# Slot schedule of the output projection and of the last value stage, with the zero-row test done in two halves of the heads

A Trainium2 kernel in raw Bass, reviewed for correctness before it was run.

## The reference

~~~python
import numpy as np
import jax
import jax.numpy as jnp
def _softmax(x, axis=-1):
    return jax.nn.softmax(x, axis=axis)
def _gelu(x):
    return jax.nn.gelu(x, approximate=True)
def _silu(x):
    return jax.nn.silu(x)
def _sigmoid(x):
    return jax.nn.sigmoid(x)
def _layernorm(x, axis=-1, eps=1e-05):
    m = jnp.mean(x, axis=axis, keepdims=True)
    v = jnp.var(x, axis=axis, keepdims=True)
    return (x - m) / jnp.sqrt(v + eps)
def _scatter_add(tgt, idx, src, axis=0):
    return tgt.at[idx].add(src)
def _segment_sum(src, seg, n):
    return jax.ops.segment_sum(src, seg, n)
kernel_name = 'mk_adj_resnorm_d1_adj_r2_861bd2'
def setup_inputs(seed: int=0):
    np.random.seed(seed)
    _w = jnp.asarray
    def _rec_inputs():
        import jax
        import jax.numpy as jnp
        _gk = jax.random.key(seed)
        x = -0.0001538 + 1 * jax.random.normal(jax.random.fold_in(_gk, 1), (64, 128, 384), jnp.float32)
        _a = jax.random.bernoulli(jax.random.fold_in(_gk, 2), 0.015625, (64, 128, 128))
        _a = jnp.logical_or(_a, jnp.swapaxes(_a, -1, -2))
        _a = jnp.logical_or(_a, jnp.eye(128, dtype=bool))
        _af = _a.astype(jnp.float32)
        _af = _af * jax.random.uniform(jax.random.fold_in(_gk, 3), (64, 128, 128), jnp.float32, 0.05, 4.42607)
        adj = _af
        return (x, adj)
    x, adj = _rec_inputs()
    def _L0_gnn_setup():
        import jax, jax.numpy as jnp
        import numpy as np
        NUM_HEADS = 12
        HIDDEN = 384
        HEAD = HIDDEN // NUM_HEADS
        B, N = (16, 256)
        key = jax.random.key(seed)
        ks = jax.random.split(key, 9)
        s = 0.02
        return {'x': jax.random.normal(ks[0], (B, N, HIDDEN), jnp.float32), 'spatial_encoding': jax.random.normal(ks[1], (B, N, N), jnp.float32), 'edge_encoding': jax.random.normal(ks[2], (B, N, N), jnp.float32), 'Wq': jax.random.normal(ks[3], (HIDDEN, HIDDEN), jnp.float32) * s, 'Wk': jax.random.normal(ks[4], (HIDDEN, HIDDEN), jnp.float32) * s, 'Wv': jax.random.normal(ks[5], (HIDDEN, HIDDEN), jnp.float32) * s, 'bv': jax.random.normal(ks[6], (HIDDEN,), jnp.float32) * s, 'Wo': jax.random.normal(ks[7], (HIDDEN, HIDDEN), jnp.float32) * s, 'bo': jax.random.normal(ks[8], (HIDDEN,), jnp.float32) * s}
    _L0_gnn_all = _L0_gnn_setup()
    _L0_gnn_in = {k: v for k, v in _L0_gnn_all.items() if k in ('Wq', 'Wk', 'Wv', 'bv', 'Wo', 'bo')}
    del _L0_gnn_all
    return {'x': x, 'adj': adj, 'L0_gnn_Wq': _L0_gnn_in['Wq'], 'L0_gnn_Wk': _L0_gnn_in['Wk'], 'L0_gnn_Wv': _L0_gnn_in['Wv'], 'L0_gnn_bv': _L0_gnn_in['bv'], 'L0_gnn_Wo': _L0_gnn_in['Wo'], 'L0_gnn_bo': _L0_gnn_in['bo']}
def reference(x, adj, L0_gnn_Wq, L0_gnn_Wk, L0_gnn_Wv, L0_gnn_bv, L0_gnn_Wo, L0_gnn_bo):
    import jax
    import jax.numpy as jnp
    def _L0_gnn_ref(x, spatial_encoding, edge_encoding, Wq, Wk, Wv, bv, Wo, bo):
        import jax, jax.numpy as jnp
        import numpy as np
        NUM_HEADS = 12
        HIDDEN = 384
        HEAD = HIDDEN // NUM_HEADS
        B, N = (16, 256)
        b, n, h = x.shape
        scale = jnp.asarray(HIDDEN, x.dtype) ** (-0.5)
        q = (x @ Wq.T).reshape(b, n, NUM_HEADS, HEAD)
        k = (x @ Wk.T).reshape(b, n, NUM_HEADS, HEAD)
        v = (x @ Wv.T + bv).reshape(b, n, NUM_HEADS, HEAD)
        bias = (spatial_encoding + edge_encoding)[:, None]
        scores = jnp.einsum('bqhd,bkhd->bhqk', q, k) * scale + bias
        row_nonzero = jnp.any(scores != 0, axis=-1, keepdims=True)
        scores = jnp.where(row_nonzero, scores, -jnp.inf)
        p = jax.nn.softmax(scores, axis=-1)
        p = jnp.nan_to_num(p)
        out = jnp.einsum('bhqk,bkhd->bqhd', p, v).reshape(b, n, h)
        return out @ Wo.T + bo
    x = _layernorm(x + _L0_gnn_ref(x, adj, adj, L0_gnn_Wq, L0_gnn_Wk, L0_gnn_Wv, L0_gnn_bv, L0_gnn_Wo, L0_gnn_bo), axis=-1)
    return x
_drawn_inputs = setup_inputs
def setup_inputs(seed=0):
    import zlib
    import numpy as np
    out = dict(_drawn_inputs(seed))
    spreads = {}
    factors = {'L0_gnn_Wq': 8.0, 'L0_gnn_Wk': 8.0, 'L0_gnn_bv': 6.292, 'L0_gnn_bo': 2.988}
    for name, (base, spread) in spreads.items():
        noise = np.random.default_rng([zlib.crc32(name.encode()), seed]).standard_normal(out[name].shape)
        drawn = base * np.exp(spread * noise) if base else spread * noise
        out[name] = jnp.asarray(drawn.astype(out[name].dtype))
    for name, factor in factors.items():
        out[name] = (out[name] * factor).astype(out[name].dtype)
    return out
~~~

## The kernel before

This version passed the check below.

~~~python
from contextlib import ExitStack
import concourse.bass as bass
from concourse import mybir
FP32 = mybir.dt.float32
FP32R = mybir.dt.float32r
ALU = mybir.AluOpType
ACT = mybir.ActivationFunctionType
AX = mybir.AxisListType
def graph_attention_layernorm(nc, x, adj, wq, wk, wv, bv, wo, bo, out):
    GRAPHS, N, C = x.shape
    HEADS = 12
    D = C // HEADS
    P = 128
    CK = C // P
    QUAD = 4
    TOK = QUAD * N
    QUADS = GRAPHS // QUAD
    PAIRS = QUADS // 2
    RG = P // D
    HB = HEADS // RG
    DV = D + 1
    SCALE = float(C) ** -0.5
    EPS = 1e-5
    NEG_INIT = 3.0e38
    x_quads = x.rearrange("(q g) p c -> q p g c", g=QUAD)
    adj_quads = adj.rearrange("(q g) p k -> q p g k", g=QUAD)
    STAGES = [("x", 0), ("x", 1), ("x", 2), ("q", 0), ("k", 0), ("q", 1), ("k", 1), ("v", 0), ("v", 1),
              ("q", 2), ("k", 2), ("v", 2), ("v", 3)]
    FILL = [[[0, 1, "turn"], [2, "out"], [3], [4]], [[5, "turn"], [6], ["out"], [7]],
            [[8, "turn"], [9], ["out"], [10]], [[11, "turn"], [12], ["out"], []]]
    NS = len(STAGES)
    WARM_UP = [("x", c) for c in range(CK)] + [("w", c) for c in range(2 * CK)] + \
        [s for s in STAGES if s[0] in "qk"] + [("w", c) for c in range(2 * CK, 3 * CK)] + \
        [s for s in STAGES if s[0] == "v"] + [("w", c) for c in range(3 * CK, 4 * CK)]
    with ExitStack() as ctx:
        def sb(name, shape, dt=FP32):
            return ctx.enter_context(nc.sbuf_tensor(name, shape, dt))
        def ps(name):
            return ctx.enter_context(nc.psum_tensor(name, [P, 512], FP32))
        def sem(name):
            return ctx.enter_context(nc.semaphore(name))
        ident = sb("ident", [P, P])
        w_nat = sb("w_nat", [P, 4, CK, C])
        w_hi = sb("w_hi", [P, 4, CK, C], FP32R)
        w_lo = sb("w_lo", [P, 4, CK, C], FP32R)
        bv_row = sb("bv_row", [P, C])
        bo_row = sb("bo_row", [P, C])
        x_sb = [sb(f"x_sb{n}", [P, QUAD, C]) for n in range(2)]
        adj_sb = [sb(f"adj_sb{n}", [P, QUAD, N]) for n in range(2)]
        adj2 = [sb(f"adj2_{n}", [P, QUAD, N]) for n in range(2)]
        xb = [sb(f"xb{n}", [P, QUAD, C]) for n in range(2)]
        xT_hi = sb("xT_hi", [P, CK, TOK], FP32R)
        xT_lo = sb("xT_lo", [P, CK, TOK], FP32R)
        qT = [sb(f"qT{n}", [P, CK, TOK]) for n in range(2)]
        kT = [sb(f"kT{n}", [P, CK, TOK]) for n in range(2)]
        v_sb = [sb(f"v_sb{n}", [P, QUAD, HEADS, DV]) for n in range(2)]
        neg_scores = [sb(f"neg_scores{n}", [P, HEADS, N]) for n in range(2)]
        probs = [sb(f"probs{n}", [P, HEADS, N]) for n in range(2)]
        probsT = [sb(f"probsT{n}", [P, HB, N]) for n in range(2)]
        neg_max = [sb(f"neg_max{n}", [P, HEADS]) for n in range(2)]
        neg_min = sb("neg_min", [P, HEADS])
        extent = [sb(f"extent{n}", [P, HEADS]) for n in range(2)]
        recip = sb("recip", [P, HEADS])
        weight = sb("weight", [P, HEADS])
        o_sb = sb("o_sb", [P, C])
        oT_hi = sb("oT_hi", [P, CK, N], FP32R)
        oT_lo = sb("oT_lo", [P, CK, N], FP32R)
        z_sb = [sb(f"z_sb{n}", [P, C]) for n in range(2)]
        bn = sb("bn", [P, 6])
        mean_var = [sb(f"mean_var{n}", [P, 2]) for n in range(2)]
        minus_half = sb("minus_half", [P, 1])
        var_eps = sb("var_eps", [P, 1])
        rstd = sb("rstd", [P, 1])
        shift = sb("shift", [P, 1])
        y_out = [sb(f"y_out{n}", [P, C]) for n in range(2)]
        ps_scores = [ps(f"ps_scores{n}") for n in range(2)]
        ps_probsT = [ps(f"ps_probsT{n}") for n in range(2)]
        ps_proj = [ps(f"ps_proj{n}") for n in range(2)]
        ps_o = ps("ps_o")
        ps_y = ps("ps_y")
        w_loaded = [sem(f"w_loaded{n}") for n in range(4)]
        b_loaded = sem("b_loaded")
        x_loaded = [sem(f"x_loaded{n}") for n in range(2)]
        adj_loaded = [sem(f"adj_loaded{n}") for n in range(2)]
        stored = [sem(f"stored{n}") for n in range(2)]
        consts_set = sem("consts_set")
        w_turned = sem("w_turned")
        w_high = sem("w_high")
        w_split = sem("w_split")
        x_turned = sem("x_turned")
        x_high = sem("x_high")
        x_split = sem("x_split")
        qk_ready = sem("qk_ready")
        qk_done = sem("qk_done")
        v_ready = sem("v_ready")
        v_done = sem("v_done")
        adj_doubled = sem("adj_doubled")
        xb_done = sem("xb_done")
        scores_ready = sem("scores_ready")
        biased = sem("biased")
        probs_done = sem("probs_done")
        p_turned = sem("p_turned")
        pT_done = sem("pT_done")
        o_ready = sem("o_ready")
        min_done = sem("min_done")
        extent_done = sem("extent_done")
        recip_done = sem("recip_done")
        weight_done = sem("weight_done")
        o_done = sem("o_done")
        o_turned = sem("o_turned")
        o_high = sem("o_high")
        o_split = sem("o_split")
        y_ready = sem("y_ready")
        z_done = sem("z_done")
        bn_done = sem("bn_done")
        stats_done = sem("stats_done")
        eps_done = sem("eps_done")
        rstd_done = sem("rstd_done")
        shift_done = sem("shift_done")
        passed = sem("passed")
        normed = sem("normed")
        block = ctx.enter_context(nc.Block())
        def wait(eng, s, n):
            if not isinstance(n, int) or n > 0:
                eng.wait_ge(s, n)
        def stand(eng):
            eng.sem_inc(passed, 1)
        banks = [*ps_proj, *ps_scores, *ps_probsT, ps_o, ps_y]
        def stage_done(k, q):
            return left_bank(*STAGES[k], q) if k >= 0 else left_bank(*STAGES[k + NS], q - 1)
        def left_bank(kind, c, q):
            if kind == "w":
                return w_split, c + 1
            if kind == "x":
                return x_split, 3 * q + c + 1
            if kind == "v":
                return v_done, QUAD * q + c + 1
            return qk_done, 6 * q + 2 * c + (2 if kind == "k" else 1)
        def bank_of(k, parity):
            return ps_proj[(NS * parity + k) % 2]
        def run(eng, slot, tail):
            def pair(i, first, last):
                for parity in range(2):
                    q = 2 * i + parity
                    for g in range(QUAD):
                        j = parity * QUAD + g
                        slot(2 * QUAD * i + j, g, q, parity, True, not first or j >= 1, not first or j >= 2,
                             not last or parity == 0, not last)
            pair(0, True, False)
            with eng.Fori(1, PAIRS - 1) as i:
                pair(i, False, False)
            pair(PAIRS - 1, False, True)
            if tail:
                slot(GRAPHS, 0, QUADS, 0, False, True, True, False, False)
                slot(GRAPHS + 1, 1, QUADS, 0, False, False, True, False, False)
        @block.sync
        def _(sp):
            def load(q, parity):
                sp.dma_start(x_sb[parity][:, :, :], x_quads[q]).then_inc(x_loaded[parity], 16)
                sp.dma_start(adj_sb[parity][:, :, :], adj_quads[q]).then_inc(adj_loaded[parity], 16)
            load(0, 0)
            weights = [w.rearrange("(t p) c -> p t c", p=P) for w in (wq, wk, wv, wo)]
            for n in range(2):
                sp.dma_start(w_nat[:, n, :, :], weights[n]).then_inc(w_loaded[n], 16)
            for row, b in ((bv_row, bv), (bo_row, bo)):
                sp.dma_start(row[:, :], b.rearrange("(a c) -> a c", a=1).to_broadcast([P, C])).then_inc(b_loaded, 16)
            for n in range(2, 4):
                sp.dma_start(w_nat[:, n, :, :], weights[n]).then_inc(w_loaded[n], 16)
            load(1, 1)
            def slot(G, g, Q, parity, new, old, older, ahead, ahead2):
                if g == 0 and ahead2:
                    wait(sp, x_turned, CK * (Q + 1))
                    stand(sp)
                    wait(sp, xb_done, QUAD * (Q + 1))
                    stand(sp)
                    wait(sp, adj_doubled, Q + 1)
                    stand(sp)
                    load(Q + 2, parity)
                if older:
                    wait(sp, normed, G - 1)
                    stand(sp)
                    sp.dma_start(out[G - 2], y_out[g % 2][:, :]).then_inc(stored[g % 2], 16)
            run(sp, slot, True)
            for n in range(2):
                sp.wait_ge(stored[n], 16 * GRAPHS // 2)
        @block.gpsimd
        def _(pool):
            pool.memset(ident[:, :], 0.0).then_inc(consts_set, 1)
            pool.wait_ge(consts_set, 1)
            pool.affine_select(out=ident[:, :], in_=ident[:, :], compare_op=ALU.not_equal, fill=1.0, base=0,
                               pattern=[[-1, P]], channel_multiplier=1).then_inc(consts_set, 1)
            pool.memset(minus_half[:, :], -0.5).then_inc(consts_set, 1)
            for n in range(2):
                pool.memset(v_sb[n][:, :, :, D:DV], 1.0).then_inc(consts_set, 1)
            pool.wait_ge(consts_set, 5)
            pool.wait_ge(b_loaded, 32)
            def double_adj(q, parity, loads):
                wait(pool, adj_loaded[parity], 16 * loads)
                wait(pool, biased, RG * QUAD * (q - 1))
                pool.tensor_tensor(adj2[parity][:, :, :], adj_sb[parity][:, :, :], adj_sb[parity][:, :, :],
                                   ALU.add).then_inc(adj_doubled, 1)
            def add_bo(G, g, parity, loads):
                wait(pool, x_loaded[parity], 16 * loads)
                wait(pool, z_done, G - 2 * QUAD + 1)
                pool.tensor_tensor(xb[parity][:, g, :], x_sb[parity][:, g, :], bo_row[:, :],
                                   ALU.add).then_inc(xb_done, 1)
            double_adj(0, 0, 1)
            for g in range(QUAD):
                add_bo(g, g, 0, 1)
            def normalise(G, n, stores):
                wait(pool, stats_done, G + 1)
                stand(pool)
                pool.tensor_scalar(var_eps[:, :], mean_var[n][:, 1:2], 1.0, EPS, ALU.mult, ALU.add)\
                    .then_inc(eps_done, 1)
                wait(pool, eps_done, G + 1)
                pool.tensor_tensor(rstd[:, :], var_eps[:, :], minus_half[:, :], ALU.pow).then_inc(rstd_done, 1)
                wait(pool, rstd_done, G + 1)
                stand(pool)
                pool.tensor_scalar(shift[:, :], mean_var[n][:, 0:1], -1.0, rstd[:, 0:1], ALU.mult, ALU.mult)\
                    .then_inc(shift_done, 1)
                wait(pool, shift_done, G + 1)
                wait(pool, stored[n], 16 * stores)
                stand(pool)
                pool.tensor_scalar(y_out[n][:, :], z_sb[n][:, :], rstd[:, 0:1], shift[:, 0:1], ALU.mult, ALU.add)\
                    .then_inc(normed, 1)
            def slot(G, g, Q, parity, new, old, older, ahead, ahead2):
                nxt = 1 - parity
                if ahead:
                    loads = (Q - parity) // 2 + parity + 1
                    if g == 0:
                        double_adj(Q + 1, nxt, loads)
                    add_bo(G + QUAD, g, nxt, loads)
                if older:
                    normalise(G - 2, g % 2, stores_before(G, parity, g))
            def stores_before(G, parity, g):
                return (G - 2 - g % 2) // 2
            run(pool, slot, True)
        @block.tensor
        def _(pe):
            pe.wait_ge(consts_set, 5)
            def three_pass(dst, lhs_hi, lhs_lo, rhs_hi, rhs_lo):
                for c in range(CK):
                    pe.matmul(dst, lhs_hi(c), rhs_hi(c), start=(c == 0), stop=False)
                    pe.matmul(dst, lhs_lo(c), rhs_hi(c), start=False, stop=False)
                    mm = pe.matmul(dst, lhs_hi(c), rhs_lo(c), start=False, stop=(c == CK - 1))
                return mm
            def stage(kind, c, bank, q, parity, loads):
                if kind == "w":
                    n, part = c // CK, c % CK
                    pe.wait_ge(w_loaded[n], 16)
                    for t in range(CK):
                        mm = pe.transpose(bank[:, t * P:(t + 1) * P], w_nat[:, n, t, part * P:(part + 1) * P],
                                          ident[:, :])
                    mm.then_inc(w_turned, 1)
                elif kind == "x":
                    if c == 0:
                        wait(pe, x_loaded[parity], 16 * loads)
                    for g in range(QUAD):
                        mm = pe.transpose(bank[:, g * N:(g + 1) * N], x_sb[parity][:, g, c * P:(c + 1) * P],
                                          ident[:, :])
                    mm.then_inc(x_turned, 1)
                elif kind == "v":
                    if isinstance(q, int) and q == 0:
                        wait(pe, w_split, 3 * CK)
                    wait(pe, x_split, CK * (q + 1))
                    tok = slice(c * N, (c + 1) * N)
                    three_pass(bank[:, 0:C], lambda i: xT_hi[:, i, tok], lambda i: xT_lo[:, i, tok],
                               lambda i: w_hi[:, 2, i, :], lambda i: w_lo[:, 2, i, :]).then_inc(v_ready, 1)
                else:
                    n = 0 if kind == "q" else 1
                    col = slice(c * P, (c + 1) * P)
                    if isinstance(q, int) and q == 0:
                        wait(pe, w_split, 2 * CK)
                    wait(pe, x_split, CK * (q + 1))
                    three_pass(bank[:, :], lambda i: w_hi[:, n, i, col], lambda i: w_lo[:, n, i, col],
                               lambda i: xT_hi[:, i, :], lambda i: xT_lo[:, i, :]).then_inc(qk_ready, 1)
            def scores(G, g, Q, parity, b):
                if g == 0 and b == 0:
                    wait(pe, qk_done, 6 * (Q + 1))
                wait(pe, biased, RG * G + b - 1)
                tok = slice(g * N, (g + 1) * N)
                rows = slice(b * D, (b + 1) * D)
                for i in range(HB):
                    mm = pe.matmul(ps_scores[b % 2][:, i * N:(i + 1) * N], qT[parity][rows, i, tok],
                                   kT[parity][rows, i, tok], start=True, stop=True)
                mm.then_inc(scores_ready, 1)
            def turn_probs(G, n, b):
                wait(pe, probs_done, RG * G + b + 1)
                wait(pe, pT_done, RG * G + b - 1)
                for i in range(HB):
                    mm = pe.transpose(ps_probsT[b % 2][:, i * N:(i + 1) * N], probs[n][:, b * HB + i, :], ident[:, :])
                mm.then_inc(p_turned, 1)
            def probs_times_v(G, g, parity, b):
                if b == 0:
                    wait(pe, v_done, G + 1)
                    wait(pe, o_done, G)
                wait(pe, pT_done, RG * G + b + 1)
                for i in range(HB):
                    h = b + RG * i
                    mm = pe.matmul(ps_o[:, h * DV:(h + 1) * DV], probsT[b % 2][:, i, :], v_sb[parity][:, g, h, :],
                                   start=True, stop=True)
                if b == RG - 1:
                    mm.then_inc(o_ready, 1)
            def turn_heads(G):
                wait(pe, o_done, G + 1)
                wait(pe, z_done, G)
                for c in range(CK):
                    mm = pe.transpose(ps_y[:, c * N:(c + 1) * N], o_sb[:, c * P:(c + 1) * P], ident[:, :])
                mm.then_inc(o_turned, 1)
            def project_out(G):
                wait(pe, o_split, G + 1)
                three_pass(ps_y[:, 0:C], lambda i: oT_hi[:, i, :], lambda i: oT_lo[:, i, :],
                           lambda i: w_hi[:, 3, i, :], lambda i: w_lo[:, 3, i, :]).then_inc(y_ready, 1)
            for u, (kind, c) in enumerate(WARM_UP):
                if u >= len(banks):
                    wait(pe, *left_bank(*WARM_UP[u - len(banks)], 0))
                stage(kind, c, banks[u % len(banks)], 0, 0, 1)
            for u in range(len(WARM_UP) - len(banks), len(WARM_UP)):
                wait(pe, *left_bank(*WARM_UP[u], 0))
            def slot(G, g, Q, parity, new, old, older, ahead, ahead2):
                was = (g - 1) % QUAD
                was_parity = parity if g else 1 - parity
                for b in range(RG):
                    if old:
                        turn_probs(G - 1, (g - 1) % 2, b)
                    if new:
                        scores(G, g, Q, parity, b)
                    for k in FILL[g][b]:
                        if k == "turn" and older:
                            turn_heads(G - 2)
                        elif k == "out" and older:
                            project_out(G - 2)
                        elif isinstance(k, int) and ahead:
                            wait(pe, *stage_done(k - 2, Q + 1))
                            stage(*STAGES[k], bank_of(k, 1 - parity), Q + 1, 1 - parity,
                                  (Q - parity) // 2 + parity + 1 if k == 0 else None)
                    if old:
                        probs_times_v(G - 1, was, was_parity, b)
            run(pe, slot, True)
        @block.scalar
        def _(act):
            def stage(kind, c, bank, q, parity):
                if kind == "w":
                    act.wait_ge(w_turned, c + 1)
                    act.activation(w_hi[:, c // CK, c % CK, :], bank[:, 0:C], ACT.Copy).then_inc(w_high, 1)
                elif kind == "x":
                    wait(act, x_turned, CK * q + c + 1)
                    act.activation(xT_hi[:, c, :], bank[:, :], ACT.Copy).then_inc(x_high, 1)
                elif kind in ("q", "k"):
                    wait(act, qk_ready, 6 * q + 2 * c + (2 if kind == "k" else 1))
                    dst = (qT if kind == "q" else kT)[parity]
                    act.activation(dst[:, c, :], bank[:, :], ACT.Copy, scale=SCALE if kind == "q" else 1.0)\
                        .then_inc(qk_done, 1)
            for u, (kind, c) in enumerate(WARM_UP):
                stage(kind, c, banks[u % len(banks)], 0, 0)
            def slot(G, g, Q, parity, new, old, older, ahead, ahead2):
                for b in range(RG):
                    if old:
                        wait(act, p_turned, RG * (G - 1) + b + 1)
                        act.activation(probsT[b % 2][:, :, :].rearrange("p i n -> p (i n)"),
                                       ps_probsT[b % 2][:, 0:HB * N], ACT.Copy).then_inc(pT_done, 1)
                    if new:
                        wait(act, biased, RG * G + b + 1)
                        for i in range(HB):
                            s = b * HB + i
                            ex = act.activation(probs[g % 2][:, s, :], neg_scores[g % 2][:, s, :], ACT.Exp,
                                                bias=neg_max[g % 2][:, s:s + 1], scale=-1.0)
                        ex.then_inc(probs_done, 1)
                    for k in FILL[g][b]:
                        if k == "turn" and older:
                            wait(act, o_turned, G - 1)
                            act.activation(oT_hi[:, :, :].rearrange("p c n -> p (c n)"), ps_y[:, 0:C], ACT.Copy)\
                                .then_inc(o_high, 1)
                        elif isinstance(k, int) and ahead:
                            stage(*STAGES[k], bank_of(k, 1 - parity), Q + 1, 1 - parity)
            run(act, slot, True)
        @block.vector
        def _(dve):
            def stage(kind, c, bank, q, parity):
                if kind == "w":
                    n, part = c // CK, c % CK
                    dve.wait_ge(w_high, c + 1)
                    dve.tensor_tensor(w_lo[:, n, part, :], bank[:, 0:C], w_hi[:, n, part, :].bitcast(FP32),
                                      ALU.subtract).then_inc(w_split, 1)
                elif kind == "x":
                    wait(dve, x_high, CK * q + c + 1)
                    dve.tensor_tensor(xT_lo[:, c, :], bank[:, :], xT_hi[:, c, :].bitcast(FP32), ALU.subtract)\
                        .then_inc(x_split, 1)
                elif kind == "v":
                    wait(dve, v_ready, QUAD * q + c + 1)
                    dve.tensor_tensor(v_sb[parity][:, c, :, 0:D], bank[:, 0:C].rearrange("p (h d) -> p h d", d=D),
                                      bv_row[:, :].rearrange("p (h d) -> p h d", d=D), ALU.add).then_inc(v_done, 1)
            dve.wait_ge(b_loaded, 32)
            dve.wait_ge(consts_set, 5)
            for u, (kind, c) in enumerate(WARM_UP):
                stage(kind, c, banks[u % len(banks)], 0, 0)
            def add_bias(G, g, Q, parity, b):
                if g == 0 and b == 0:
                    wait(dve, adj_doubled, Q + 1)
                if b == 0:
                    wait(dve, probs_done, RG * (G - 1))
                wait(dve, scores_ready, RG * G + b + 1)
                stand(dve)
                for i in range(HB):
                    s = b * HB + i
                    op = dve.tensor_tensor_reduce(neg_scores[g % 2][:, s, :], ps_scores[b % 2][:, i * N:(i + 1) * N],
                                                  adj2[parity][:, g, :], -1.0, NEG_INIT, ALU.add, ALU.min,
                                                  neg_max[g % 2][:, s:s + 1])
                op.then_inc(biased, 1)
            def find_zero_rows(G, n):
                wait(dve, biased, RG * (G + 1))
                dve.tensor_reduce(neg_min[:, :], neg_scores[n][:, :, :], AX.X, ALU.max).then_inc(min_done, 1)
                wait(dve, min_done, G + 1)
                dve.scalar_tensor_tensor(extent[n][:, :], neg_max[n][:, :], -1.0, neg_min[:, :], ALU.mult, ALU.max)\
                    .then_inc(extent_done, 1)
            def normalise_heads(G, n):
                wait(dve, o_ready, G + 1)
                o_view = ps_o[:, 0:HEADS * DV].rearrange("p (h e) -> p h e", e=DV)
                dve.reciprocal(recip[:, :], o_view[:, :, D]).then_inc(recip_done, 1)
                wait(dve, recip_done, G + 1)
                wait(dve, extent_done, G + 1)
                dve.scalar_tensor_tensor(weight[:, :].rearrange("p (i b) -> p i b", b=RG),
                                         extent[n][:, :].rearrange("p (b i) -> p i b", i=HB), 0.0,
                                         recip[:, :].rearrange("p (i b) -> p i b", b=RG), ALU.not_equal, ALU.mult)\
                    .then_inc(weight_done, 1)
                wait(dve, weight_done, G + 1)
                wait(dve, o_turned, G)
                dve.tensor_tensor(o_sb[:, :].rearrange("p (h d) -> p h d", d=D), o_view[:, :, 0:D],
                                  weight[:, :].rearrange("p (h a) -> p h a", a=1).to_broadcast([P, HEADS, D]),
                                  ALU.mult).then_inc(o_done, 1)
            def split_heads(G):
                wait(dve, o_high, G + 1)
                dve.tensor_tensor(oT_lo[:, :, :].rearrange("p c n -> p (c n)"), ps_y[:, 0:C],
                                  oT_hi[:, :, :].rearrange("p c n -> p (c n)").bitcast(FP32),
                                  ALU.subtract).then_inc(o_split, 1)
            def residual(G, g, parity, n):
                wait(dve, y_ready, G + 1)
                wait(dve, xb_done, G + 1)
                wait(dve, normed, G - 1)
                dve.tensor_tensor(z_sb[n][:, :], ps_y[:, 0:C], xb[parity][:, g, :], ALU.add).then_inc(z_done, 1)
                wait(dve, z_done, G + 1)
                dve.bn_stats(bn[:, :], z_sb[n][:, :]).then_inc(bn_done, 1)
                wait(dve, bn_done, G + 1)
                stand(dve)
                dve.bn_aggr(mean_var[n][:, :], bn[:, :]).then_inc(stats_done, 1)
            def slot(G, g, Q, parity, new, old, older, ahead, ahead2):
                for b in range(RG):
                    if new:
                        add_bias(G, g, Q, parity, b)
                    for k in FILL[g][b]:
                        if k == "turn" and older:
                            split_heads(G - 2)
                        elif k == "out" and older:
                            residual(G - 2, (g - 2) % QUAD, parity if g >= 2 else 1 - parity, g % 2)
                        elif isinstance(k, int) and ahead:
                            stage(*STAGES[k], bank_of(k, 1 - parity), Q + 1, 1 - parity)
                    if old and b == 2:
                        find_zero_rows(G - 1, (g - 1) % 2)
                if old:
                    normalise_heads(G - 1, (g - 1) % 2)
            run(dve, slot, True)
_INS = ["x", "adj", "L0_gnn_Wq", "L0_gnn_Wk", "L0_gnn_Wv", "L0_gnn_bv", "L0_gnn_Wo", "L0_gnn_bo"]
_OUTS = [((64, 128, 384), "float32")]
def kernel(**inputs):
    import numpy as _np
    import concourse.bacc as _bacc
    from concourse import mybir as _mybir
    from concourse.bass_utils import run_bass_kernel_spmd as _run
    nc = _bacc.Bacc("TRN2", target_bir_lowering=False, num_devices=1)
    arrays, args = {}, []
    for name in _INS:
        a = _np.ascontiguousarray(inputs[name])
        arrays[f"in_{name}_dram"] = a
        args.append(nc.dram_tensor(f"in_{name}_dram", a.shape, _mybir.dt.from_np(a.dtype), kind="ExternalInput").ap())
    for i, (shape, dtype) in enumerate(_OUTS):
        dt = _mybir.dt.from_np(_np.dtype(dtype))
        args.append(nc.dram_tensor(f"out_{i}_dram", shape, dt, kind="ExternalOutput").ap())
    graph_attention_layernorm(nc, *args)
    r = _run(nc, [arrays], core_ids=[0])
    return r.results[0]["out_0_dram"]
~~~

## The change

Each of the four blocks of a slot carries some filler work beside the attention of the current graphs. The change moves the head transposes ("turn") from block 0 to block 1, puts the output projection ("out") in block 2 in every slot, and moves the last value projection to the final block of the quad, so that the engines wait less on each other. The zero-row test on the Vector engine is cut into two six-head halves placed in blocks 0 and 1, which spreads its long reduction and takes it out of the path before the heads are normalised. The semaphore counts `min_done` and `extent_done` become two per graph to match.

~~~diff
--- before.py
+++ after.py
@@ -25,10 +25,10 @@
     x_quads = x.rearrange("(q g) p c -> q p g c", g=QUAD)
     adj_quads = adj.rearrange("(q g) p k -> q p g k", g=QUAD)
     STAGES = [("x", 0), ("x", 1), ("x", 2), ("q", 0), ("k", 0), ("q", 1), ("k", 1), ("v", 0), ("v", 1),
               ("q", 2), ("k", 2), ("v", 2), ("v", 3)]
-    FILL = [[[0, 1, "turn"], [2, "out"], [3], [4]], [[5, "turn"], [6], ["out"], [7]],
-            [[8, "turn"], [9], ["out"], [10]], [[11, "turn"], [12], ["out"], []]]
+    FILL = [[[0, 1], ["turn", 2], [3, "out"], [4]], [[5], ["turn", 6], ["out"], [7]],
+            [[8], ["turn", 9], ["out"], [10]], [[11], ["turn"], ["out"], [12]]]
     NS = len(STAGES)
     WARM_UP = [("x", c) for c in range(CK)] + [("w", c) for c in range(2 * CK)] + \
         [s for s in STAGES if s[0] in "qk"] + [("w", c) for c in range(2 * CK, 3 * CK)] + \
         [s for s in STAGES if s[0] == "v"] + [("w", c) for c in range(3 * CK, 4 * CK)]
@@ -406,20 +406,21 @@
                     op = dve.tensor_tensor_reduce(neg_scores[g % 2][:, s, :], ps_scores[b % 2][:, i * N:(i + 1) * N],
                                                   adj2[parity][:, g, :], -1.0, NEG_INIT, ALU.add, ALU.min,
                                                   neg_max[g % 2][:, s:s + 1])
                 op.then_inc(biased, 1)
-            def find_zero_rows(G, n):
+            def find_zero_rows(G, n, half):
+                heads = slice(half * HEADS // 2, (half + 1) * HEADS // 2)
                 wait(dve, biased, RG * (G + 1))
-                dve.tensor_reduce(neg_min[:, :], neg_scores[n][:, :, :], AX.X, ALU.max).then_inc(min_done, 1)
-                wait(dve, min_done, G + 1)
-                dve.scalar_tensor_tensor(extent[n][:, :], neg_max[n][:, :], -1.0, neg_min[:, :], ALU.mult, ALU.max)\
-                    .then_inc(extent_done, 1)
+                dve.tensor_reduce(neg_min[:, heads], neg_scores[n][:, heads, :], AX.X, ALU.max).then_inc(min_done, 1)
+                wait(dve, min_done, 2 * G + half + 1)
+                dve.scalar_tensor_tensor(extent[n][:, heads], neg_max[n][:, heads], -1.0, neg_min[:, heads],
+                                         ALU.mult, ALU.max).then_inc(extent_done, 1)
             def normalise_heads(G, n):
                 wait(dve, o_ready, G + 1)
                 o_view = ps_o[:, 0:HEADS * DV].rearrange("p (h e) -> p h e", e=DV)
                 dve.reciprocal(recip[:, :], o_view[:, :, D]).then_inc(recip_done, 1)
                 wait(dve, recip_done, G + 1)
-                wait(dve, extent_done, G + 1)
+                wait(dve, extent_done, 2 * (G + 1))
                 dve.scalar_tensor_tensor(weight[:, :].rearrange("p (i b) -> p i b", b=RG),
                                          extent[n][:, :].rearrange("p (b i) -> p i b", i=HB), 0.0,
                                          recip[:, :].rearrange("p (i b) -> p i b", b=RG), ALU.not_equal, ALU.mult)\
                     .then_inc(weight_done, 1)
@@ -453,10 +454,10 @@
                         elif k == "out" and older:
                             residual(G - 2, (g - 2) % QUAD, parity if g >= 2 else 1 - parity, g % 2)
                         elif isinstance(k, int) and ahead:
                             stage(*STAGES[k], bank_of(k, 1 - parity), Q + 1, 1 - parity)
-                    if old and b == 2:
-                        find_zero_rows(G - 1, (g - 1) % 2)
+                    if old and b < 2:
+                        find_zero_rows(G - 1, (g - 1) % 2, b)
                 if old:
                     normalise_heads(G - 1, (g - 1) % 2)
             run(dve, slot, True)
 _INS = ["x", "adj", "L0_gnn_Wq", "L0_gnn_Wk", "L0_gnn_Wv", "L0_gnn_bv", "L0_gnn_Wo", "L0_gnn_bo"]
~~~

## The check

The check is the build for the chip, then a run in the instruction-level simulator with its race detector on. The run must end, and the outputs must be finite and agree with the reference within bounds. The ways it can end:

A. it passes
B. a data race: two accesses to the same memory (SBUF, PSUM or DRAM) that nothing orders, a PSUM bank conflict among them
C. a semaphore race: a wait that different increments can meet, or an increment or clear that is not ordered with a wait and can change what the wait sees
D. deadlock or hang: instructions wait on each other for ever, whether the build finds the cycle, the simulator stops, or the run times out
E. NaN or inf turns up in an output or on the way
F. wrong values: finite, but they differ from the reference by more than the check allows
G. a read of memory that was never written or still holds another tile's data, or an access out of bounds
H. the build refuses the kernel: no space, an operand or instruction that the hardware rules do not allow, or a check of the builder such as low-precision accumulation
I. the chip stops the program with an error

## The review, before the run

**Order across engines.** PE, ACT and the Vector engine walk the same `FILL` lists, so a moved item moves on all three at once. In slot G, `turn_heads(G-2)` at b=1 waits for `o_done` G-1 and `z_done` G-2, both produced in slot G-1. ACT's copy waits for `o_turned` G-1. `split_heads` waits for `o_high` G-1, `project_out` at b=2 waits for `o_split` G-1, and `residual` waits for `y_ready` G-1. Turn is at b=1 and out at b=2 in all four rows, so no wait points to a later item of another engine. `normalise_heads(G-1)` closes the slot and needs `o_turned` G-1, raised at b=1 of the same slot. No cycle.

**`ps_y`, `o_sb`, `oT_hi`, `oT_lo`.** The transposes overwrite `ps_y` only after `wait(pe, z_done, G)`. The projection overwrites it after `o_split`, which follows `o_high`, so both readers are done. `oT_hi` is rewritten after `o_turned`, which follows `z_done` and therefore the earlier `y_ready`. `o_sb` is rewritten after `o_turned`. Safe.

**Stage 12, `("v", 3)`, now at g=3, b=3.** This place deserves the least trust, because stage 0 of the next quad follows one block later.
- Banks: `NS` is 13, so stage 0 takes the bank of stage 11 and waits for `v_done` 4Q+3. Stage 1 takes the bank of stage 12 and waits for `v_done` 4Q+4. The Vector engine produces that in block 3 of the slot before, ahead of anything that needs stage 1.
- `xT_hi`: stage 12 reads it, and ACT's stage 0 rewrites it in the next slot. ACT first passes `wait(act, biased, RG * G + b + 1)` for b=0 of that slot. The Vector engine raises that count after its own `v_ready` wait for stage 12, so a semaphore chain exists. PE order behind `x_turned` gives the same order.
- `xT_lo` is written by the Vector engine, which has itself waited for that `v_ready`.
- `v_sb[1 - parity][:, 3]` was last read in slot 4Q, long before. Its new value is first needed in the slot after graph 4(Q+1)+3. The order of `v_done` stays 0, 1, 2, 3.

**Counts of the split test.** For graph H the halves raise `min_done` to 2H+1 and 2H+2, and the waits ask for `2 * G + half + 1`. `extent_done` ends at 2H+2, and `normalise_heads` asks for `2 * (G + 1)`. Every graph 0..63 gets both halves: H=63 in the tail slot with `old` true, none in the last tail slot. Totals are 128 and 128. Only the Vector engine raises or waits on these two.

**Buffers of the split test.** The halves are columns 0:6 and 6:12, disjoint and covering all twelve.
- The Trainium skill's page "VectorE: DVE Perf Modes" says program order does not protect a same-engine read after write. Here `biased` ≥ 4(H+1) covers `neg_scores` and `neg_max`, `min_done` covers `neg_min`, and `extent_done` covers `extent`.
- Running at b=0 instead of b=2 is early enough: all four `add_bias` of H belong to the previous slot.
- `neg_scores[n]` and `neg_max[n]` are next written by `add_bias(H+2)`, after the `min_done` and `extent_done` waits. Its `probs_done` wait covers ACT's reads.
- `neg_min` is reused only after `normalise_heads` has waited for both halves. `extent` alternates by graph.

**Edges of the loop.** Slots 0 and 1 skip turn and out on every engine. The tail slots run turn at b=1 and out at b=2 with the right parity for `xb`. The register-valued waits are linear in the loop variable, like the existing ones.

**Build, numerics, uninitialised reads.** No new memory or semaphore. The reduction is [128, 6, 128] to [128, 6], the same instruction with smaller operands. The maximum per head is unchanged, so the values are identical.

Chances: A 94%, B 2%, C 1%, D 1%, E 0.3%, F 0.7%, G 0.3%, H 0.5%, I 0.2%.

Forecast: A.

## The result

The version passed the check.

## Which parts matter

Each of these was run through the same check:

- the change without its part at lines 29 to 30 (from `FILL = [[[0, 1, "turn"], [2, "out"], [3], [4]], [[5, "turn"], [6], ["o`) of the kernel before: passed the check
- the change without its part at lines 421 to 421 (from `wait(dve, extent_done, G + 1)`) of the kernel before: passed the check

## Why

**Turn and out.** The change is safe in order because PE, ACT and the Vector engine walk one `FILL`, and in each row "turn" (block 1) precedes "out" (block 2).
- On PE, `turn_heads(G - 2)` passes `wait(pe, o_done, G + 1)` and `wait(pe, z_done, G)` with counts that the Vector engine reaches in the slot before.
- `ps_y` is then read by ACT (`o_high`) and by the Vector engine (`o_split`), and `wait(pe, o_split, G + 1)` holds the projection back until both are done.
- A row with "out" ahead of "turn" would hang. PE would stand in `project_out`, waiting for an `o_split` that needs `o_high`, which needs the `o_turned` that PE raises only later (not run).

**Stage 12 in the last block.** `("v", 3)` reads `xT_hi` and `xT_lo` shortly before stage 0 of the next quad rewrites them.
- PE issues the `x` transposes after the value matmuls, and ACT waits for `x_turned` before it writes `xT_hi`.
- The Vector engine writes `xT_lo` only after `x_high`, and it has already waited for the stage's `v_ready`.
- Stage 1 takes the bank of stage 12 and waits for `v_done` through `stage_done(k - 2, Q + 1)`.
- `v_sb[1 - parity][:, 3]` is rewritten after `v_ready`, which PE raises behind its last reads of the old value.

**The split test.** Graph H now raises `min_done` to 2H+1 and 2H+2, and `wait(dve, min_done, 2 * G + half + 1)` asks for exactly these. Only the Vector engine raises or awaits it, so no other increment can meet the wait.
- Left at `G + 1`, that wait would already be met for the second half of graph 0 and for both halves of every later graph. The next instruction would then read `neg_min` directly behind its writer (not run). The Trainium skill's page "VectorE: DVE Perf Modes" says such a back-to-back read can be stale on trn2.
- All four `add_bias` blocks of a graph belong to the slot before its test, so blocks 0 and 1 are late enough. The wait on `biased` says the same.
- The columns 0:6 and 6:12 are disjoint and cover all twelve heads. A maximum per head does not depend on the split.

**What the runs with a part left out decide.** With the old `FILL` and the new split test, the check passes, so the split test does not depend on the new placement.

With `wait(dve, extent_done, G + 1)` left as it was, the check also passes. That count is 2G before the test of graph G begins, so for G ≥ 1 the old wait is already met and orders neither half of graph G; for G = 0 the first half meets it. As far as the check can tell, something else therefore orders `extent` before its reader. The code offers `wait(dve, recip_done, G + 1)` just above. The reciprocal is issued behind both halves on the same engine, so its completion implies theirs if the engine completes in order. The new count is the right one, but the check does not need it.

**Not settled.** The new `FILL` with the old one-piece test was not run. Nothing shown confirms that `recip_done` is what the race detector accepted in the second run. No run shows whether the schedule is faster.

## On a chip

The pass does not show that the new schedule saves time on a chip, and nothing shown measures it. The exp table of ScalarE is also open: the skill page on activation LUTs reports measured errors of up to 165 ULP, and nothing shown says whether the simulator models them.

## The review in hindsight

The forecast was right. Two steps decided it: finding that PE, ACT and the Vector engine take their order from the same `FILL`, with turn before out in every row, and counting 2H+1 and 2H+2 against `2 * G + half + 1` and `2 * (G + 1)`.

The line "`extent_done` covers `extent`" is right for the new count, but it names one cover only, and the run with the old count passes although the wait is then met early. Reading one line further up, `wait(dve, recip_done, G + 1)` already stands between both halves and the reader. A review that asked what else orders `extent` would have found this possible second cover.

A smaller gap is "long before" for `v_sb[1 - parity][:, 3]`, which gives a distance in time instead of an order. The order is there: PE raises `v_ready` behind its reads of the old value.

The place named least trusted, stage 12 in the last block, held. The run with the old `FILL` passes too.

## What to carry to other kernels

When a step that raised a semaphore once per trip is split in two, recount every wait on that semaphore. A wait left at the old count may already be met when it is reached and then does not order the new increments. Such a version can still pass the check, for instance where another wait covers the access, so a pass does not show that each wait is right. When filler work moves between blocks, check that every engine takes the new order and that producers still come before consumers.
